# A change to a kernel

A Trainium2 kernel in raw Bass. Each change is traced through the code before it is run; then its result is given, and at the end why.

## The inputs

From the reference program:

~~~python
kernel_name = 'mk_seq_postln_d1_jaxref_r8_17b564'
~~~

The reference program's inputs, by name, type and shape:

~~~text
L0_attn_x: float32 [16, 512, 128]
L0_attn_Wz: float32 [128, 256]
L0_attn_Win: float32 [128, 648]
L0_attn_Wzg: float32 [256, 512]
L0_attn_Wout: float32 [512, 128]
L0_attn_dt_bias: float32 [8]
L0_attn_A_log: float32 [8]
L0_attn_D_param: float32 [8]
L0_ffn_P_w: float32 [64, 128]
L0_ffn_U1: float32 [12, 64]
L0_ffn_U2: float32 [12, 64]
L0_ffn_U3: float32 [12, 64]
L0_ffn_W1: float32 [12, 512, 128]
L0_ffn_W2: float32 [12, 128, 512]
L0_ffn_b2: float32 [12, 128]
~~~

## The kernel

This version passes the check below. Parts that the changes do not touch are left out, as marked.

~~~python
from contextlib import ExitStack
import numpy as np
import concourse.bass as bass
from concourse import mybir
F32 = mybir.dt.float32
F32R = mybir.dt.float32r
I32 = mybir.dt.int32
U32 = mybir.dt.uint32
ALU = mybir.AluOpType
ACT = mybir.ActivationFunctionType
AX = mybir.AxisListType
P = 128
D = 128
NB, T = 16, 512
NC = T // P
H, HD, NS = 8, 64, 64
NQ = H // 2
DI = H * HD
DZ = 2 * D
NK = DZ // P
E, TOPK = 12, 3
HID = 512
NH = HID // P
NG = E * D // T
EG = E // NG
NR = 3
WCOLS = 32
B2ROW = E * NC
LN_EPS = 1e-5
LOG_EXP = "natural_log_exp_and_others"
MIX_USES = (
# ... lines 32 to 37 left out
    + [("out", "v", 1), ("lg", "lg", 1)]
)
MIX_USE = {u[0]: n for n, u in enumerate(MIX_USES)}
NX = 2
class Batch:
    def __init__(self, reg, off):
        self.reg, self.off = reg, off
    def prev(self):
        return Batch(self.reg, self.off - 1)
    def index(self):
        if self.reg is None:
            return self.off
        return self.reg + self.off if self.off else self.reg
class Product:
    def __init__(self, sem, name, n, step=1):
        self.sem, self.name, self.n, self.step = sem, name, n, step
        self.done = 0
def layer_program(nc, x, Wz, Win, Wzg, Wout, dt_bias, A_log, D_param, P_w, U1T, U2T, U3T, W1T, W2T, b2, out):
    ctx = ExitStack()
    with ctx:
        def sb(name, shape, dt=F32):
            return ctx.enter_context(nc.sbuf_tensor(name, shape, dt))
# ... lines 60 to 64 left out
        wzg_hi, wzg_lo = sb("wzg_hi", [P, NK, DI], F32R), sb("wzg_lo", [P, NK, DI], F32R)
# ... lines 66 to 73 left out
        bias_b, neg_a, d_b = sb("bias_b", [P, H]), sb("neg_a", [P, H]), sb("d_b", [P, H])
# ... lines 75 to 77 left out
        BT, CT = sb("BT", [P, T]), sb("CT", [P, T])
        B_tok = sb("B_tok", [P, NC, NS])
        Xd = sb("Xd", [P, NC, DI])
# ... lines 81 to 88 left out
        zg = sb("zg", [P, NQ, T])
        dt_s = sb("dt_s", [P, 6, NC * H])
        delta, a_rows = sb("delta", [P, NC, H]), sb("a_rows", [P, H, NC])
        a = a_rows[:, :, :].rearrange("p h c -> p c h")
        a_hi, a_lo = sb("a_hi", [P, NC, H], F32R), sb("a_lo", [P, NC, H], F32R)
        ends = sb("ends", [P, (NC - 1) * H])
        total = sb("total", [P, NC * NQ])
        silu = Wt[:, 0, :].rearrange("p (k t) -> p k t", k=NK)
# ... lines 97 to 100 left out
        dw_dram = nc.dram_tensor("dw_rows", (E, T), F32, kind="Internal").ap()
        dA_dram = nc.dram_tensor("dA_rows", (H, T), F32, kind="Internal").ap()
        cum_dram = nc.dram_tensor("cum_rows", (H, T), F32, kind="Internal").ap()
# ... lines 104 to 109 left out
        sp_hi, sp_lo = sb("sp_hi", [P, NH, T], F32R), sb("sp_lo", [P, NH, T], F32R)
# ... lines 111 to 118 left out
        xb = [ctx.enter_context(nc.psum_tensor(f"mix_bank{n}", [P, T], F32)) for n in range(NX)]
        hb = [ctx.enter_context(nc.psum_tensor(f"exp_bank{n}", [P, T], F32)) for n in range(NH)]
        rb = ctx.enter_context(nc.psum_tensor("turn_bank", [P, T], F32))
        unit = ctx.enter_context(nc.psum_tensor("unit_bank", [P, T], F32))
        prods = {}
        def product(name, n, step=1):
            prods[name] = Product(ctx.enter_context(nc.semaphore(name)), name, n, step)
# ... lines 126 to 144 left out
            product(f"ctd_in{n}", NQ, 16)
        sems = {n: ctx.enter_context(nc.semaphore("set_" + n)) for n in
                ("win", "wz", "wzg", "wbdt", "small", "decay_par", "ring0", "ring1", "ring2", "ring3",
                 "late0", "late1", "late2", "late3", "late4", "b2_in", "x_first", "w_hi", "w_lo0", "w_lo1",
                 "ident", "masks", "cast", "chain", "alog", "neg_a", "ps_r", "router", "pad", "zero")}
        waited = {}
        def wait(eng, name, b, k=None):
            p = prods[name]
            v = b.off * p.n * p.step + (p.n if k is None else k) * p.step
            seen = waited.setdefault(id(eng), {})
            if (b.reg is None and v <= 0) or seen.get(name, -10**9) >= v:
                return
            seen[name] = v
            eng.wait_ge(p.sem, v if b.reg is None else b.reg * (p.n * p.step) + v)
            if eng is SP:
                alone(SP)
        def alone(eng):
            eng.nop(nofuse=True)
        def sig(name, ins):
            p = prods[name]
            p.done += 1
            ins.then_inc(p.sem, p.step)
        def link(eng, name, b, ins, count):
            count[0] += 1
            sig(name, ins)
            wait(eng, name, b, count[0])
        def mm3(ps, pairs, start=True, stop=True, before=lambda j: None):
            last = None
            n = len(pairs)
            for j, (s_hi, s_lo, m_hi, m_lo) in enumerate(pairs):
                before(j)
                nc.tensor.matmul(ps, s_hi, m_hi, start=start and j == 0, stop=False)
                nc.tensor.matmul(ps, s_hi, m_lo, start=False, stop=False)
                last = nc.tensor.matmul(ps, s_lo, m_hi, start=False, stop=stop and j == n - 1)
            return last
        def mix_bank(b, use):
            n = MIX_USE[use]
            if n >= NX:
                before, owner = n - NX, b
            else:
                before, owner = max(m for m in range(len(MIX_USES)) if m % NX == n), b.prev()
            name, reader, k = MIX_USES[before]
            if name == "dwT":
                owner = owner.prev()
                if owner.reg is None and owner.off == 0:
                    name, reader, k = MIX_USES[MIX_USE["lg"] - NX]
            wait(nc.tensor, reader, owner, k)
            return xb[n % NX]
        def first(b):
            return b.reg is None and b.off == 0
        def bank_of(use):
            return xb[MIX_USE[use] % NX]
        tok = lambda c: slice(c * P, (c + 1) * P)
        PE, DVE, AC, PO, SP = nc.tensor, nc.vector, nc.scalar, nc.gpsimd, nc.sync
        NCAST = 7
        mix_stage = Xd[:, :, :].rearrange("p c n -> p (c n)")
        st_win, st_wz = mix_stage[:, 0:648], mix_stage[:, 648:904]
        st_wzg = Wt[:, 1, :].rearrange("p (k n) -> p k n", k=NK)
        def round_rest(n, src, hi, lo, scale=None):
            if scale is None:
                DVE.tensor_copy(hi, src).then_inc(sems["chain"], 1)
            DVE.wait_ge(sems["chain"], n)
            if scale is None:
                DVE.tensor_tensor(lo, src, hi.bitcast(F32), ALU.subtract).then_inc(sems["cast"], 1)
            else:
                DVE.scalar_tensor_tensor(lo, src, scale, hi.bitcast(F32), ALU.mult, ALU.subtract).then_inc(sems["cast"], 1)
        def setup(eng):
            if eng is SP:
                SP.dma_start(x_in[:, :, :], x[0].rearrange("(c p) d -> p c d", p=P)).then_inc(prods["x_in"].sem, 16)
                SP.dma_start(st_win, Win[:, :]).then_inc(sems["win"], 16)
                SP.dma_start(st_wz, Wz[:, :]).then_inc(sems["wz"], 16)
                SP.dma_start(bias_b[:, :], dt_bias.partition_broadcast(P)).then_inc(sems["decay_par"], 16)
                SP.dma_start(neg_a[:, :], A_log.partition_broadcast(P)).then_inc(sems["decay_par"], 16)
                SP.dma_start(d_b[:, :], D_param.partition_broadcast(P)).then_inc(sems["decay_par"], 16)
                SP.dma_start(st_wzg, Wzg.rearrange("(k p) n -> p k n", p=P)).then_inc(sems["wzg"], 16)
                SP.wait_ge(sems["pad"], 6)
                SP.dma_start(dA_dram.rearrange("h (c t) -> (h c) t", t=P), cum_t[0:H * NC, :]).then_inc(sems["zero"], 16)
# ... lines 222 to 257 left out
        def setup_z(eng):
            if eng is DVE:
                DVE.wait_ge(sems["wz"], 16)
                round_rest(2, st_wz, wz_hi[:, :], wz_lo[:, :])
                round_rest(3, st_win[:, 2 * NS + H:], wx_hi[:, :], wx_lo[:, :])
            if eng is PE:
                PE.wait_ge(sems["cast"], 1)
                PE.wait_ge(sems["wbdt"], 2)
        def setup_zg(eng):
            if eng is AC:
                AC.wait_ge(sems["wzg"], 16)
                AC.activation(wzg_hi[:, :, :], st_wzg, ACT.Copy, scale=0.5).then_inc(sems["chain"], 1)
            if eng is DVE:
                DVE.wait_ge(sems["masks"], 6)
                DVE.wait_ge(sems["ident"], 2)
                DVE.tensor_copy(strict_r[:, :], strict).then_inc(sems["cast"], 1)
                DVE.tensor_copy(iota_e[:, :], iota_i[:, :]).then_inc(sems["cast"], 1)
                DVE.tensor_copy(unit[:, :], ident4[:, :]).then_inc(sems["cast"], 1)
                round_rest(4, st_wzg, wzg_hi[:, :, :], wzg_lo[:, :, :], 0.5)
                DVE.wait_ge(sems["cast"], NCAST)
                DVE.wait_ge(sems["decay_par"], 48)
        NW, RING, LATE = 2 * E, 4, 4
        N1, NV = 16, 8
        late_slot = (0, 1, 2, 3, 0, 1, 4, 0)
        late_stage = [Gh[0][:, :, :].rearrange("p c t -> p (c t)"),
                      Gh[1][:, :, :].rearrange("p c t -> p (c t)"), seg_b[0][:, :], seg_b[1][:, :],
                      acc[:, :, :].rearrange("p c d -> p (c d)")]
        def w_tile(k):
            if k < E:
                return W1T[:, k, :], w1_hi[:, k, :], w1_lo[:, k, :]
            kc, g = divmod(k - E, NG)
            cols = slice(g * T, (g + 1) * T)
            return W2T[kc * P:(kc + 1) * P, cols], w2_hi[:, kc, cols], w2_lo[:, kc, cols]
        def w_stage(k):
            if k < N1:
                return fbuf[:, k % RING, :], sems[f"ring{k % RING}"], 16 * (k // RING + 1)
            slot = late_slot[k - N1]
            return late_stage[slot], sems[f"late{slot}"], 16 * late_slot[:k - N1 + 1].count(slot)
        def w_before(k):
            if k < N1:
                return k - RING
            same = [j for j in range(N1, k) if late_slot[j - N1] == late_slot[k - N1]]
            return same[-1] if same else -1
        def on_dve(k):
            return k < NV and k % 2 == 1
        def rests(k):
            return (k + 1) // 2 if on_dve(k) else (k // 2 + 1 if k < NV else k - NV // 2 + 1)
        def load_w(eng, ks):
            for k in ks:
                at, landed, n = w_stage(k)
                if eng is SP:
                    old = w_before(k)
                    if old >= 0:
                        SP.wait_ge(sems["w_hi"], old + 1)
                        SP.wait_ge(sems["w_lo1" if on_dve(old) else "w_lo0"], rests(old))
                        SP.wait_ge(landed, n - 16)
                    SP.dma_start(at, w_tile(k)[0]).then_inc(landed, 16)
        def split_w(eng, ks):
            for k in ks:
                _, hi, lo = w_tile(k)
                at, landed, n = w_stage(k)
                if eng is AC:
                    AC.wait_ge(landed, n)
                    AC.copy(hi, at).then_inc(sems["w_hi"], 1)
                if eng is (DVE if on_dve(k) else PO):
                    eng.wait_ge(sems["w_hi"], k + 1)
                    eng.tensor_tensor(lo, at, hi.bitcast(F32), ALU.subtract).then_inc(sems["w_lo1" if on_dve(k) else "w_lo0"], 1)
                if k + RING < N1:
                    load_w(eng, [k + RING])
        def load_b2(eng):
            if eng is SP:
                for c in range(NC):
                    SP.dma_start(b2_sb[B2ROW + c:B2ROW + E * NC:NC, c, :], b2[:, :]).then_inc(sems["b2_in"], 16)
        def late_free(eng):
            if eng is SP:
                wait(SP, "W", Batch(None, 0))
                wait(SP, "scan", Batch(None, 0))
        def late_over(eng):
            if eng is SP:
                SP.wait_ge(sems["w_lo0"], rests(N1 + LATE - 1))
        def first_weights_ready(eng):
            if eng in (PE, DVE, AC):
                eng.wait_ge(sems["w_lo0"], rests(N1 - 1))
                eng.wait_ge(sems["w_lo1"], rests(NV - 1))
                eng.wait_ge(sems["w_hi"], N1)
        def second_weights_ready(eng):
            if eng is PE:
                PE.wait_ge(sems["b2_in"], 16 * NC)
            if eng in (PE, AC, DVE):
                eng.wait_ge(sems["w_lo0"], rests(NW - 1))
        def neg_a_ready(eng):
            if eng is AC:
                AC.wait_ge(sems["decay_par"], 48)
                AC.activation(neg_a[:, :], neg_a[:, :], ACT.Exp).then_inc(sems["alog"], 1)
            if eng is DVE:
                DVE.wait_ge(sems["alog"], 1)
                DVE.tensor_scalar(neg_a[:, :], neg_a[:, :], -1.0, None, ALU.mult).then_inc(sems["neg_a"], 1)
            if eng is PO:
                PO.wait_ge(sems["neg_a"], 1)
        def router_product(eng):
            if eng is PE:
                PE.wait_ge(sems["small"], 16 * 5)
                PE.wait_ge(sems["pad"], 6)
                PE.matmul(rb[:, 0:NR * E], pw, ut[:, 0:NR * E], start=True, stop=True).then_inc(sems["ps_r"], 1)
            if eng is DVE:
                DVE.wait_ge(sems["ps_r"], 1)
                DVE.tensor_copy(router[:, :], rb[:, 0:NR * E]).then_inc(sems["router"], 1)
        def mix_x(eng, b, early=False):
            if eng is PE:
                if early:
                    PE.wait_ge(sems["x_first"], 16)
                else:
                    wait(PE, "x_in", b)
                xs = acc if early else x_in
                ps = mix_bank(b, "xT")
                for c in range(NC):
                    last = PE.transpose(ps[:, tok(c)], xs[:, c, :], ident[:, :])
                sig("ps_xT", last)
            if eng is AC:
                wait(AC, "ps_xT", b)
                wait(AC, "ps_yq", b.prev())
                AC.copy(xT_hi[:, :], bank_of("xT")[:, :])
                sig("xT", AC.copy(xT[:, :], bank_of("xT")[:, :]))
            if eng is DVE:
                wait(DVE, "xT", b)
                wait(DVE, "ps_yq", b.prev())
                sig("xT_lo", DVE.tensor_tensor(xT_lo[:, :], xT[:, :], xT_hi[:, :].bitcast(F32), ALU.subtract))
        def mix_dt(eng, b):
            if eng is PE:
                wait(PE, "xT", b)
                ps = mix_bank(b, "dtB")
                for c in range(NC):
                    last = PE.matmul(ps[:, c * P:c * P + NS + H], xT[:, tok(c)], wbdt[:, :], start=True, stop=True)
                sig("ps_dtB", last)
            ps = bank_of("dtB")[:, :].rearrange("p (c n) -> p c n", c=NC)
            e, u, den, one, m, q = (dt_s[:, n, :] for n in range(6))
            flat = delta[:, :, :].rearrange("p c h -> p (c h)")
            if eng is AC:
                wait(AC, "ps_dtB", b)
                wait(AC, "ps_st", b.prev())
                AC.copy(B_tok[:, :, :], ps[:, :, 0:NS])
                wait(AC, "G_dt", b.prev())
                sig("dt_raw", AC.copy(delta[:, :, :], ps[:, :, NS:NS + H]))
        def mix_step(eng, b):
            e, u, den, one, m, q = (dt_s[:, n, :] for n in range(6))
            flat = delta[:, :, :].rearrange("p c h -> p (c h)")
            if eng is AC:
                AC.preload_act_table_set(LOG_EXP)
                wait(AC, "dt_v", b, 4)
                sig("dt_s", AC.activation(e, e, ACT.Exp))
                wait(AC, "dt_v", b, 5)
                sig("dt_s", AC.activation(m, u, ACT.Ln))
            if eng is DVE:
                wait(DVE, "dt_v", b, 8)
                sig("dt_q", DVE.reciprocal(q, den))
            if eng is PO:
                n = [0]
                def step(ins):
                    link(PO, "dt_v", b, ins, n)
                    alone(PO)
                wait(PO, "dt_raw", b)
                step(PO.tensor_tensor(delta[:, :, :], delta[:, :, :], bias_b[:, :].unsqueeze(1).to_broadcast([P, NC, H]),
                                      ALU.add))
                step(PO.tensor_scalar(e, flat, 0.0, None, ALU.min))
                step(PO.tensor_scalar(flat, flat, 0.0, None, ALU.max))
                step(PO.tensor_tensor(e, e, flat, ALU.subtract))
                wait(PO, "dt_s", b, 1)
                alone(PO)
                step(PO.tensor_scalar(u, e, 1.0, None, ALU.add))
                step(PO.tensor_scalar(den, u, -1.0, None, ALU.add))
                step(PO.tensor_scalar(one, den, 0.0, None, ALU.is_equal))
                step(PO.tensor_tensor(den, den, one, ALU.add))
                wait(PO, "dt_q", b)
                step(PO.tensor_tensor(q, q, e, ALU.mult))
                wait(PO, "dt_s", b, 2)
                step(PO.tensor_tensor(q, q, m, ALU.mult))
                step(PO.tensor_tensor(one, one, e, ALU.mult))
                step(PO.tensor_tensor(q, q, one, ALU.add))
                step(PO.tensor_tensor(flat, flat, q, ALU.add))
                wait(PO, "ps_ends", b.prev())
                wait(PO, "ps_dA", b.prev())
                step(PO.tensor_tensor(a, delta[:, :, :], neg_a[:, :].unsqueeze(1).to_broadcast([P, NC, H]), ALU.mult))
                step(PO.tensor_copy(a_hi[:, :, :], a))
                sig("a_split", PO.tensor_tensor(a_lo[:, :, :], a, a_hi[:, :, :].bitcast(F32), ALU.subtract))
        def mix_bc(eng, b):
            if eng is PE:
                wait(PE, "xT_lo", b)
                ps = mix_bank(b, "BC")
                sig("ps_BC", mm3(ps[:, :], [(wbc_hi[:, :], wbc_lo[:, :], xT_hi[:, :], xT_lo[:, :])]))
            if eng is AC:
                wait(AC, "ps_BC", b)
                wait(AC, "ps_G", b.prev())
                wait(AC, "ctd", b.prev())
                AC.copy(BT[0:NS, :], bank_of("BC")[0:NS, :])
                AC.copy(CT[0:NS, :], bank_of("BC")[NS:2 * NS, :])
                sig("BC", AC.copy(CT[NS:2 * NS, :], bank_of("BC")[NS:2 * NS, :]))
# ... lines 454 to 458 left out
        def x_rows(b):
            return x[b.index()].rearrange("(c p) d -> p c d", p=P) if b.reg is None else \
                x[bass.ds(b.index(), 1), :, :].rearrange("o (c p) d -> p (o c) d", p=P)
# ... lines 462 to 464 left out
        def mix_z(eng, b):
            for k in range(NK):
                if eng is PE:
                    wait(PE, "xT_lo", b)
                    ps = mix_bank(b, f"z{k}")
                    w = slice(k * P, (k + 1) * P)
                    sig("ps_z", mm3(ps[:, :], [(wz_hi[:, w], wz_lo[:, w], xT_hi[:, :], xT_lo[:, :])]))
                if eng is AC:
                    wait(AC, "ps_z", b, k + 1)
                    wait(AC, "ps_yq", b.prev())
                    sig("tanh", AC.activation(silu[:, k, :], bank_of(f"z{k}")[:, :], ACT.Tanh, scale=0.5))
                if eng is DVE:
                    wait(DVE, "tanh", b, k + 1)
                    sig("silu", DVE.scalar_tensor_tensor(silu[:, k, :], silu[:, k, :], 1.0, bank_of(f"z{k}")[:, :],
                                                         ALU.add, ALU.mult))
        def mix_silu_split(eng, b):
            for k in range(NK):
                if eng is AC:
                    wait(AC, "silu", b, k + 1)
                    wait(AC, "ps_y", b.prev().prev())
                    sig("silu_hi", AC.copy(sp_hi[:, k, :], silu[:, k, :]))
                if eng is PO:
                    wait(PO, "silu_hi", b, k + 1)
                    sig("silu_lo", PO.tensor_tensor(sp_lo[:, k, :], silu[:, k, :], sp_hi[:, k, :].bitcast(F32),
                                                    ALU.subtract))
        def mix_X(eng, b, cs):
            for c in cs:
                if eng is PE:
                    ps = mix_bank(b, f"X{c}")
                    sig("ps_X", mm3(ps[:, :], [(xT_hi[:, tok(c)], xT_lo[:, tok(c)], wx_hi[:, :], wx_lo[:, :])]))
                if eng is DVE:
                    wait(DVE, "ps_X", b, c + 1)
                    wait(DVE, "ps_yq", b.prev())
                    sig("Xd", DVE.tensor_copy(Xd[:, c, :], bank_of(f"X{c}")[:, :]))
        def mix_zg(eng, b):
            for q in range(NQ):
                if eng is PE:
                    wait(PE, "silu_lo", b)
                    ps = mix_bank(b, f"zg{q}")
                    w = slice(q * P, (q + 1) * P)
                    sig("ps_zg", mm3(ps[:, :], [(wzg_hi[:, k, w], wzg_lo[:, k, w], sp_hi[:, k, :], sp_lo[:, k, :])
                                                for k in range(NK)]))
                if eng is AC:
                    wait(AC, "ps_zg", b, q + 1)
                    wait(AC, "ps_out", b.prev())
                    sig("zg", AC.copy(zg[:, q, :], bank_of(f"zg{q}")[:, :]))
        R1 = slice(0, H * NC)
        def mix_rates(eng, b):
            if eng is PE:
                wait(PE, "a_split", b)
                ps = mix_bank(b, "rates")
                sig("ps_dA", PE.transpose(ps[R1, 0:P], a_rows[:, :, :].rearrange("p h c -> p (h c)"), ident[:, :]))
            if eng is AC:
                wait(AC, "ps_ends", b)
                wait(AC, "ecum", b.prev())
                wait(AC, "rates_out", b.prev())
                sig("dA", AC.activation(dA_t[R1, :], bank_of("rates")[R1, 0:P], ACT.Exp))
            if eng is DVE:
                wait(DVE, "dA", b)
                wait(DVE, "rates_out", b.prev())
                sig("ecum", DVE.tensor_tensor_scan(cum_t[R1, :], dA_t[R1, :], upper[R1, P - 1:P].to_broadcast([H * NC, P]),
                                                   1.0, ALU.mult, ALU.mult))
            if eng is SP:
                wait(SP, "dA", b)
                wait(SP, "scan", b.prev())
                sig("rates_out", SP.dma_start(dA_dram.rearrange("h (c t) -> (h c) t", t=P)[:, 1:P], dA_t[R1, 1:P]))
                wait(SP, "ecum", b)
                wait(SP, "ctd", b.prev())
                sig("rates_out", SP.dma_start(cum_dram.rearrange("h (c t) -> (h c) t", t=P), cum_t[R1, :]))
                wait(SP, "rates_out", b)
                seg_row(b, 0)
                seg_row(b, 1)
                start_row(b, 0)
                start_row(b, 1)
        def seg_row(b, h):
            sig(f"seg_in{h % 2}", SP.dma_start(seg_b[h % 2][:, :], dA_dram[h].partition_broadcast(P)))
        def start_row(b, q):
            wait(SP, "ps_yq", b if q >= 2 else b.prev(), q - 1 if q >= 2 else None)
            for j in range(2):
                sig(f"ctd_in{q % 2}", SP.dma_start(ctd[j * NS:(j + 1) * NS, q % 2, :],
                                                   cum_dram[2 * q + j, P:T].partition_broadcast(NS)))
        def mix_scores(eng, b):
            if eng is PE:
                wait(PE, "BC", b)
                ps = mix_bank(b, "G")
                for c in range(NC):
                    last = PE.matmul(ps[:, tok(c)], BT[:, tok(c)], CT[:, tok(c)], start=True, stop=True)
                sig("ps_G", last)
            if eng is AC:
                wait(AC, "ps_G", b)
                wait(AC, "G_dt", b.prev())
                sig("Gm", AC.copy(Gm[:, :, :].rearrange("p c t -> p (c t)"), bank_of("G")[:, :]))
        def mix_ends(eng, b):
            if eng is PE:
                wait(PE, "a_split", b)
                ps = bank_of("rates")
                for part, first in ((a_hi, True), (a_lo, False)):
                    PE.matmul(ps[:, P:P + (NC - 1) * H], strict_r[:, :], part[:, 0:NC - 1, :].rearrange("p c h -> p (c h)"),
                              start=first, stop=not first)
                sig("ps_ends", PE.matmul(ps[:, P + 64:P + 64 + NC * H], upper[:, P - 1:P].to_broadcast([P, P]),
                                         a_rows[:, :, :].rearrange("p h c -> p (h c)"), start=True, stop=True))
            if eng is AC:
                wait(AC, "ps_ends", b)
                wait(AC, "Xde", b.prev())
                wait(AC, "state", b.prev())
                AC.activation(ends[:, :], bank_of("rates")[:, P:P + (NC - 1) * H], ACT.Exp)
                for j in range(2):
                    n = slice(j * NS, (j + 1) * NS)
                    sums = bank_of("rates")[n, P + 64:P + 64 + NC * H].rearrange("p (q j c) -> p j c q", q=NQ, j=2)
                    last = AC.activation(total[n, :].rearrange("p (c q) -> p c q", c=NC), sums[:, j], ACT.Exp)
                sig("ends", last)
            if eng is PO:
                wait(PO, "ends", b)
                flat = delta[:, 0:NC - 1, :].rearrange("p c h -> p (c h)")
                sig("end_dt", PO.tensor_tensor(ends[:, :], ends[:, :], flat, ALU.mult))
                wait(PO, "end_dt", b)
                alone(PO)
                for c in range(NC - 1):
                    wait(PO, "Xd", b, c + 1)
                    wait(PO, "silu_lo", b)
                    sig("Xde", PO.tensor_tensor(
                        Xde[:, c, :].rearrange("p (h n) -> p h n", h=H), Xd[:, c, :].rearrange("p (h n) -> p h n", h=H),
                        ends[:, c * H:(c + 1) * H].unsqueeze(2).to_broadcast([P, H, HD]), ALU.mult))
        def mix_states(eng, b):
            N = NQ * HD
            place = (("st01", 0, 1), ("st01", N, 1), ("st2", 0, 2))
            if eng is PE:
                for c, (use, at, _) in enumerate(place):
                    if c != 1:
                        wait(PE, "Xde", b, 2 if c == 0 else 3)
                        ps = mix_bank(b, use)
                    xv = Xde[:, c, :].rearrange("p (q j n) -> p j q n", j=2, n=HD)
                    for j in range(2):
                        last = PE.matmul(ps[j * NS:(j + 1) * NS, at:at + N].rearrange("p (q n) -> p q n", n=HD),
                                         B_tok[:, c, :], xv[:, j], start=True, stop=True)
                    if c > 0:
                        sig("ps_st", last)
            if eng is DVE:
                for c, (use, at, k) in enumerate(place):
                    ps = bank_of(use)[:, at:at + N]
                    wait(DVE, "ps_st", b, k)
                    wait(DVE, "ps_yq", b.prev())
                    if c == 0:
                        sig("state", DVE.tensor_copy(S[:, 0, :], ps))
                    else:
                        wait(DVE, "state", b, c)
                        sig("st_tmp", DVE.tensor_tensor(
                            St[:, :].rearrange("p (q n) -> p q n", n=HD), S[:, c - 1, :].rearrange("p (q n) -> p q n", n=HD),
                            total[:, c * NQ:(c + 1) * NQ].unsqueeze(2).to_broadcast([P, NQ, HD]), ALU.mult))
                        wait(DVE, "st_tmp", b, c)
                        sig("state", DVE.tensor_tensor(S[:, c, :], St[:, :], ps, ALU.add))
        def mix_score_step(eng, b, h):
            G = Gh[h % 2]
            if eng is AC:
                wait(AC, "Gm", b)
                if h >= 2:
                    wait(AC, "W", b, h - 1)
                else:
                    wait(AC, "W", b.prev())
                for c in range(NC):
                    last = AC.activation(G[:, c, :], Gm[:, c, :], ACT.Copy, scale=delta[:, c, h:h + 1])
                sig("G_dt", last)
        def mix_score_skip(eng, b, h):
            G = Gh[h % 2]
            if eng is DVE:
                wait(DVE, "G_dt", b, h + 1)
                flat = G[:, :, :].rearrange("p c t -> p (c t)")
                sig("G_skip", DVE.scalar_tensor_tensor(flat, unit[:, :], d_b[:, h:h + 1], flat, ALU.mult, ALU.add))
        def mix_decay(eng, b, h):
            q, j = divmod(h, 2)
            W = Wt[:, q % 2, j * T:(j + 1) * T]
            if eng is DVE:
                wait(DVE, f"seg_in{h % 2}", b, h // 2 + 1)
                wait(DVE, "ps_st", b)
                if q >= 2:
                    wait(DVE, "ps_yq", b, q - 1)
                sig("scan", DVE.tensor_tensor_scan(W, seg_b[h % 2][:, :], unit[:, :], 0.0, ALU.mult, ALU.add))
            if eng is SP and h + 2 < H:
                wait(SP, "scan", b, h + 1)
                seg_row(b, h + 2)
            if eng is PO:
                wait(PO, "scan", b, h + 1)
                wait(PO, "G_skip", b, h + 1)
                sig("W", PO.tensor_tensor(W, W, Gh[h % 2][:, :, :].rearrange("p c t -> p (c t)"), ALU.mult))
# ... lines 649 to 653 left out
        def mix_y(eng, b, q):
            if eng is PE:
                ps = mix_bank(b, f"y{q}")
                wait(PE, "W", b, 2 * q + 2)
                for c in range(NC):
                    for j in range(2):
                        h = 2 * q + j
                        at = j * T + c * P
                        PE.matmul(ps[j * HD:(j + 1) * HD, tok(c)], Xd[:, c, h * HD:(h + 1) * HD],
                                  Wt[:, q % 2, at:at + P], start=(c == 0), stop=False)
                wait(PE, "state", b)
                wait(PE, "ctd", b, q + 1)
                alone(PE)
                for c in range(1, NC):
                    for j in range(2):
                        n = slice(j * NS, (j + 1) * NS)
                        last = PE.matmul(ps[j * HD:(j + 1) * HD, tok(c)], S[n, c - 1, q * HD:(q + 1) * HD],
                                         ctd[n, q % 2, (c - 1) * P:c * P],
                                         start=False, stop=c == NC - 1)
                sig("ps_yq", last)
            if eng is SP and q + 2 < NQ:
                start_row(b, q + 2)
            if eng is DVE:
                wait(DVE, "ps_yq", b, q + 1)
                wait(DVE, "zg", b, q + 1)
                sig("gated", DVE.tensor_tensor(zg[:, q, :], bank_of(f"y{q}")[:, :], zg[:, q, :], ALU.mult))
        def mix_out(eng, b):
            if eng is PE:
                wait(PE, "gated", b)
                ps = mix_bank(b, "out")
                for c in range(NC):
                    for q in range(NQ):
                        last = PE.matmul(ps[:, tok(c)], zg[:, q, tok(c)], wout[:, q, :], start=(q == 0), stop=(q == NQ - 1))
                sig("ps_out", last)
            if eng is DVE:
                wait(DVE, "ps_out", b)
                sig("v", DVE.tensor_tensor(x_in[:, :, :], bank_of("out")[:, :].rearrange("p (c d) -> p c d", c=NC),
                                           x_in[:, :, :], ALU.add))
# ... lines 692 to 763 left out
        def route_weights(eng, b):
            NGR = NC * NR
# ... lines 766 to 898 left out
        def expert_out(eng, b, c, gs=range(NG)):
# ... lines 900 to 941 left out
        def experts(eng, b, es, ahead):
            for e in es:
                while ahead[0] <= min(e + 2, E - 1):
                    expert_prep(eng, b, ahead[0])
                    ahead[0] += 1
                expert_in(eng, b, e)
        def body(eng, b, front_next, norm_before=True):
# ... lines 949 to 973 left out
            else:
                split_w(eng, range(N1 + LATE, NW - 1))
                load_w(eng, [NW - 1])
                split_w(eng, [NW - 1])
                if eng is AC:
                    AC.wait_ge(sems["w_lo0"], rests(NW - 1))
            mix_score_step(eng, b, 0)
            experts(eng, p, [2], ahead)
            mix_score_skip(eng, b, 0)
# ... lines 983 to 999 left out
                    mix_score_skip(eng, b, 2 * q + 2)
                    mix_decay(eng, b, 2 * q + 2)
                    mix_score_step(eng, b, 2 * q + 3)
            experts(eng, p, range(e, E), ahead)
            mix_y(eng, b, NQ - 1)
            expert_gelu(eng, p)
            if not norm_before:
# ... lines 1007 to 1034 left out
        def mixer_alone(eng, b):
            mix_x(eng, b)
            setup_z(eng)
            neg_a_ready(eng)
            mix_bc(eng, b)
            mix_dt(eng, b)
            if eng is PE:
                PE.wait_ge(sems["cast"], 3)
            mix_z(eng, b)
            if eng is not DVE:
                setup_zg(eng)
                mix_step(eng, b)
            mix_silu_split(eng, b)
            mix_X(eng, b, range(2))
            if eng is DVE:
                setup_zg(eng)
                mix_step(eng, b)
            mix_scores(eng, b)
            split_w(eng, range(0, 2))
            if eng is PE:
                PE.wait_ge(sems["masks"], 6)
                PE.wait_ge(sems["cast"], NCAST)
            if eng in (SP, DVE):
                eng.wait_ge(sems["zero"], 16)
            mix_rates(eng, b)
            mix_ends(eng, b)
            mix_X(eng, b, [2])
            split_w(eng, range(2, 4))
            mix_zg(eng, b)
            mix_X(eng, b, [3])
            router_product(eng)
            mix_score_step(eng, b, 0)
            mix_score_step(eng, b, 1)
            mix_score_skip(eng, b, 0)
            mix_score_skip(eng, b, 1)
            mix_states(eng, b)
            mix_decay(eng, b, 0)
            split_w(eng, range(4, 8))
            nxt = Batch(None, 1)
            k = 8
            for q in range(NQ):
                mix_from_start(eng, b, q)
                if q > 0:
                    mix_score_skip(eng, b, 2 * q + 1)
                mix_decay(eng, b, 2 * q + 1)
                if q > 0:
                    mix_y(eng, b, q - 1)
                if q < NQ - 1:
                    mix_score_step(eng, b, 2 * q + 2)
                split_w(eng, [k])
                if q < NQ - 1:
                    mix_score_skip(eng, b, 2 * q + 2)
                    mix_decay(eng, b, 2 * q + 2)
                    mix_score_step(eng, b, 2 * q + 3)
                    split_w(eng, [k + 1])
                k += 2
            mix_y(eng, b, NQ - 1)
            split_w(eng, [k - 1])
            if eng is SP:
                SP.dma_start(acc[:, :, :], x_rows(nxt)).then_inc(sems["x_first"], 16)
            late_free(eng)
            load_w(eng, range(N1, N1 + LATE))
# ... lines 1097 to 1197 left out
def kernel(L0_attn_x, L0_attn_Wz, L0_attn_Win, L0_attn_Wzg, L0_attn_Wout, L0_attn_dt_bias, L0_attn_A_log,
# ... lines 1199 to 1212 left out
    aps = [nc.dram_tensor("in_" + k, v.shape, mybir.dt.from_np(v.dtype), kind="ExternalInput").ap() for k, v in arrays.items()]
    res = nc.dram_tensor("result", (NB, T, D), F32, kind="ExternalOutput").ap()
# ... lines 1215 to 1218 left out
~~~

## The check

Each version is built for the chip and then run in the instruction-level simulator with its race detector on. The run must end, and the outputs must be finite and agree with the reference within bounds. A version can fail by a data race, a semaphore race, a deadlock, NaN or inf, wrong values, a read of memory that it has not written, or a refusal by the build. The simulator fills memory that was never written with NaN and refuses most reads of bytes that still belong to an earlier tile.

## Change 1, to the kernel above

~~~diff
--- before.py
+++ after.py
@@ -38,6 +38,10 @@
     + [("out", "v", 1), ("lg", "lg", 1)]
 )
 MIX_USE = {u[0]: n for n, u in enumerate(MIX_USES)}
+MIX_FIRST = (
+    MIX_USES[:MIX_USE["X2"] + 1] + [("X3", "Xd", 4), ("st01", "state", 2), ("st2", "state", 3)]
+    + [(f"zg{q}", "zg", n + 1) for n, q in enumerate((1, 0, 3, 2))] + MIX_USES[MIX_USE["st2"] + 1:]
+)
 NX = 2
 class Batch:
     def __init__(self, reg, off):
@@ -145,7 +149,7 @@
             product(f"ctd_in{n}", NQ, 16)
         sems = {n: ctx.enter_context(nc.semaphore("set_" + n)) for n in
                 ("win", "wz", "wzg", "wbdt", "small", "decay_par", "ring0", "ring1", "ring2", "ring3",
-                 "late0", "late1", "late2", "late3", "late4", "b2_in", "x_first", "w_hi", "w_lo0", "w_lo1",
+                 "late0", "late1", "late2", "late3", "late4", "b2_in", "x_first", "w_hi", "w_hi_p", "w_lo0", "w_lo1",
                  "ident", "masks", "cast", "chain", "alog", "neg_a", "ps_r", "router", "pad", "zero")}
         waited = {}
         def wait(eng, name, b, k=None):
@@ -178,12 +182,14 @@
                 last = nc.tensor.matmul(ps, s_lo, m_hi, start=False, stop=stop and j == n - 1)
             return last
         def mix_bank(b, use):
-            n = MIX_USE[use]
+            uses = MIX_FIRST if first(b) else MIX_USES
+            n = [u[0] for u in uses].index(use)
+            assert n % NX == MIX_USE[use] % NX
             if n >= NX:
                 before, owner = n - NX, b
             else:
                 before, owner = max(m for m in range(len(MIX_USES)) if m % NX == n), b.prev()
-            name, reader, k = MIX_USES[before]
+            name, reader, k = uses[before]
             if name == "dwT":
                 owner = owner.prev()
                 if owner.reg is None and owner.off == 0:
@@ -277,7 +283,7 @@
                 DVE.wait_ge(sems["cast"], NCAST)
                 DVE.wait_ge(sems["decay_par"], 48)
         NW, RING, LATE = 2 * E, 4, 4
-        N1, NV = 16, 8
+        N1, NHP, LO_V = 16, 3, (3, 5)
         late_slot = (0, 1, 2, 3, 0, 1, 4, 0)
         late_stage = [Gh[0][:, :, :].rearrange("p c t -> p (c t)"),
                       Gh[1][:, :, :].rearrange("p c t -> p (c t)"), seg_b[0][:, :], seg_b[1][:, :],
@@ -299,16 +305,17 @@
             same = [j for j in range(N1, k) if late_slot[j - N1] == late_slot[k - N1]]
             return same[-1] if same else -1
         def on_dve(k):
-            return k < NV and k % 2 == 1
+            return k in LO_V
         def rests(k):
-            return (k + 1) // 2 if on_dve(k) else (k // 2 + 1 if k < NV else k - NV // 2 + 1)
+            return sum(on_dve(j) == on_dve(k) for j in range(k + 1))
         def load_w(eng, ks):
             for k in ks:
                 at, landed, n = w_stage(k)
                 if eng is SP:
                     old = w_before(k)
                     if old >= 0:
-                        SP.wait_ge(sems["w_hi"], old + 1)
+                        if old >= NHP:
+                            SP.wait_ge(sems["w_hi"], old - NHP + 1)
                         SP.wait_ge(sems["w_lo1" if on_dve(old) else "w_lo0"], rests(old))
                         SP.wait_ge(landed, n - 16)
                     SP.dma_start(at, w_tile(k)[0]).then_inc(landed, 16)
@@ -316,11 +323,17 @@
             for k in ks:
                 _, hi, lo = w_tile(k)
                 at, landed, n = w_stage(k)
-                if eng is AC:
+                if k < NHP:
+                    if eng is PO:
+                        PO.wait_ge(landed, n)
+                        PO.tensor_copy(hi, at).then_inc(sems["w_hi_p"], 1)
+                        PO.wait_ge(sems["w_hi_p"], k + 1)
+                elif eng is AC:
                     AC.wait_ge(landed, n)
                     AC.copy(hi, at).then_inc(sems["w_hi"], 1)
                 if eng is (DVE if on_dve(k) else PO):
-                    eng.wait_ge(sems["w_hi"], k + 1)
+                    if k >= NHP:
+                        eng.wait_ge(sems["w_hi"], k - NHP + 1)
                     eng.tensor_tensor(lo, at, hi.bitcast(F32), ALU.subtract).then_inc(sems["w_lo1" if on_dve(k) else "w_lo0"], 1)
                 if k + RING < N1:
                     load_w(eng, [k + RING])
@@ -338,8 +351,8 @@
         def first_weights_ready(eng):
             if eng in (PE, DVE, AC):
                 eng.wait_ge(sems["w_lo0"], rests(N1 - 1))
-                eng.wait_ge(sems["w_lo1"], rests(NV - 1))
-                eng.wait_ge(sems["w_hi"], N1)
+                eng.wait_ge(sems["w_lo1"], len(LO_V))
+                eng.wait_ge(sems["w_hi"], N1 - NHP)
         def second_weights_ready(eng):
             if eng is PE:
                 PE.wait_ge(sems["b2_in"], 16 * NC)
@@ -352,8 +365,8 @@
             if eng is DVE:
                 DVE.wait_ge(sems["alog"], 1)
                 DVE.tensor_scalar(neg_a[:, :], neg_a[:, :], -1.0, None, ALU.mult).then_inc(sems["neg_a"], 1)
-            if eng is PO:
-                PO.wait_ge(sems["neg_a"], 1)
+            if eng in (PO, DVE):
+                eng.wait_ge(sems["neg_a"], 1)
         def router_product(eng):
             if eng is PE:
                 PE.wait_ge(sems["small"], 16 * 5)
@@ -398,47 +411,50 @@
                 AC.copy(B_tok[:, :, :], ps[:, :, 0:NS])
                 wait(AC, "G_dt", b.prev())
                 sig("dt_raw", AC.copy(delta[:, :, :], ps[:, :, NS:NS + H]))
-        def mix_step(eng, b):
+        def mix_step(eng, b, on=PO, table=True):
             e, u, den, one, m, q = (dt_s[:, n, :] for n in range(6))
             flat = delta[:, :, :].rearrange("p c h -> p (c h)")
             if eng is AC:
-                AC.preload_act_table_set(LOG_EXP)
+                if table:
+                    AC.preload_act_table_set(LOG_EXP)
                 wait(AC, "dt_v", b, 4)
                 sig("dt_s", AC.activation(e, e, ACT.Exp))
                 wait(AC, "dt_v", b, 5)
                 sig("dt_s", AC.activation(m, u, ACT.Ln))
-            if eng is DVE:
+            if eng is DVE and on is PO:
                 wait(DVE, "dt_v", b, 8)
                 sig("dt_q", DVE.reciprocal(q, den))
-            if eng is PO:
+            if eng is on:
                 n = [0]
                 def step(ins):
-                    link(PO, "dt_v", b, ins, n)
-                    alone(PO)
-                wait(PO, "dt_raw", b)
-                step(PO.tensor_tensor(delta[:, :, :], delta[:, :, :], bias_b[:, :].unsqueeze(1).to_broadcast([P, NC, H]),
+                    link(on, "dt_v", b, ins, n)
+                    alone(on)
+                wait(on, "dt_raw", b)
+                step(on.tensor_tensor(delta[:, :, :], delta[:, :, :], bias_b[:, :].unsqueeze(1).to_broadcast([P, NC, H]),
                                       ALU.add))
-                step(PO.tensor_scalar(e, flat, 0.0, None, ALU.min))
-                step(PO.tensor_scalar(flat, flat, 0.0, None, ALU.max))
-                step(PO.tensor_tensor(e, e, flat, ALU.subtract))
-                wait(PO, "dt_s", b, 1)
-                alone(PO)
-                step(PO.tensor_scalar(u, e, 1.0, None, ALU.add))
-                step(PO.tensor_scalar(den, u, -1.0, None, ALU.add))
-                step(PO.tensor_scalar(one, den, 0.0, None, ALU.is_equal))
-                step(PO.tensor_tensor(den, den, one, ALU.add))
-                wait(PO, "dt_q", b)
-                step(PO.tensor_tensor(q, q, e, ALU.mult))
-                wait(PO, "dt_s", b, 2)
-                step(PO.tensor_tensor(q, q, m, ALU.mult))
-                step(PO.tensor_tensor(one, one, e, ALU.mult))
-                step(PO.tensor_tensor(q, q, one, ALU.add))
-                step(PO.tensor_tensor(flat, flat, q, ALU.add))
-                wait(PO, "ps_ends", b.prev())
-                wait(PO, "ps_dA", b.prev())
-                step(PO.tensor_tensor(a, delta[:, :, :], neg_a[:, :].unsqueeze(1).to_broadcast([P, NC, H]), ALU.mult))
-                step(PO.tensor_copy(a_hi[:, :, :], a))
-                sig("a_split", PO.tensor_tensor(a_lo[:, :, :], a, a_hi[:, :, :].bitcast(F32), ALU.subtract))
+                step(on.tensor_scalar(e, flat, 0.0, None, ALU.min))
+                step(on.tensor_scalar(flat, flat, 0.0, None, ALU.max))
+                step(on.tensor_tensor(e, e, flat, ALU.subtract))
+                wait(on, "dt_s", b, 1)
+                alone(on)
+                step(on.tensor_scalar(u, e, 1.0, None, ALU.add))
+                step(on.tensor_scalar(den, u, -1.0, None, ALU.add))
+                step(on.tensor_scalar(one, den, 0.0, None, ALU.is_equal))
+                step(on.tensor_tensor(den, den, one, ALU.add))
+                if on is DVE:
+                    sig("dt_q", DVE.reciprocal(q, den))
+                wait(on, "dt_q", b)
+                step(on.tensor_tensor(q, q, e, ALU.mult))
+                wait(on, "dt_s", b, 2)
+                step(on.tensor_tensor(q, q, m, ALU.mult))
+                step(on.tensor_tensor(one, one, e, ALU.mult))
+                step(on.tensor_tensor(q, q, one, ALU.add))
+                step(on.tensor_tensor(flat, flat, q, ALU.add))
+                wait(on, "ps_ends", b.prev())
+                wait(on, "ps_dA", b.prev())
+                step(on.tensor_tensor(a, delta[:, :, :], neg_a[:, :].unsqueeze(1).to_broadcast([P, NC, H]), ALU.mult))
+                step(on.tensor_copy(a_hi[:, :, :], a))
+                sig("a_split", on.tensor_tensor(a_lo[:, :, :], a, a_hi[:, :, :].bitcast(F32), ALU.subtract))
         def mix_bc(eng, b):
             if eng is PE:
                 wait(PE, "xT_lo", b)
@@ -477,15 +493,15 @@
                     wait(DVE, "tanh", b, k + 1)
                     sig("silu", DVE.scalar_tensor_tensor(silu[:, k, :], silu[:, k, :], 1.0, bank_of(f"z{k}")[:, :],
                                                          ALU.add, ALU.mult))
-        def mix_silu_split(eng, b):
+        def mix_silu_split(eng, b, on=PO):
             for k in range(NK):
                 if eng is AC:
                     wait(AC, "silu", b, k + 1)
                     wait(AC, "ps_y", b.prev().prev())
                     sig("silu_hi", AC.copy(sp_hi[:, k, :], silu[:, k, :]))
-                if eng is PO:
-                    wait(PO, "silu_hi", b, k + 1)
-                    sig("silu_lo", PO.tensor_tensor(sp_lo[:, k, :], silu[:, k, :], sp_hi[:, k, :].bitcast(F32),
+                if eng is on:
+                    wait(on, "silu_hi", b, k + 1)
+                    sig("silu_lo", on.tensor_tensor(sp_lo[:, k, :], silu[:, k, :], sp_hi[:, k, :].bitcast(F32),
                                                     ALU.subtract))
         def mix_X(eng, b, cs):
             for c in cs:
@@ -497,7 +513,7 @@
                     wait(DVE, "ps_yq", b.prev())
                     sig("Xd", DVE.tensor_copy(Xd[:, c, :], bank_of(f"X{c}")[:, :]))
         def mix_zg(eng, b):
-            for q in range(NQ):
+            for n, q in enumerate((1, 0, 3, 2) if first(b) else range(NQ)):
                 if eng is PE:
                     wait(PE, "silu_lo", b)
                     ps = mix_bank(b, f"zg{q}")
@@ -505,7 +521,7 @@
                     sig("ps_zg", mm3(ps[:, :], [(wzg_hi[:, k, w], wzg_lo[:, k, w], sp_hi[:, k, :], sp_lo[:, k, :])
                                                 for k in range(NK)]))
                 if eng is AC:
-                    wait(AC, "ps_zg", b, q + 1)
+                    wait(AC, "ps_zg", b, n + 1)
                     wait(AC, "ps_out", b.prev())
                     sig("zg", AC.copy(zg[:, q, :], bank_of(f"zg{q}")[:, :]))
         R1 = slice(0, H * NC)
@@ -675,7 +691,7 @@
                 start_row(b, q + 2)
             if eng is DVE:
                 wait(DVE, "ps_yq", b, q + 1)
-                wait(DVE, "zg", b, q + 1)
+                wait(DVE, "zg", b, NQ if first(b) else q + 1)
                 sig("gated", DVE.tensor_tensor(zg[:, q, :], bank_of(f"y{q}")[:, :], zg[:, q, :], ALU.mult))
         def mix_out(eng, b):
             if eng is PE:
@@ -1036,40 +1052,41 @@
             mix_x(eng, b)
             setup_z(eng)
             neg_a_ready(eng)
+            setup_zg(eng)
             mix_bc(eng, b)
             mix_dt(eng, b)
+            split_w(eng, range(0, 2))
+            if eng is not SP:
+                split_w(eng, [2])
             if eng is PE:
                 PE.wait_ge(sems["cast"], 3)
+            mix_step(eng, b, on=DVE, table=False)
             mix_z(eng, b)
-            if eng is not DVE:
-                setup_zg(eng)
-                mix_step(eng, b)
-            mix_silu_split(eng, b)
             mix_X(eng, b, range(2))
-            if eng is DVE:
-                setup_zg(eng)
-                mix_step(eng, b)
+            mix_silu_split(eng, b, on=DVE)
+            if eng is AC:
+                AC.preload_act_table_set(LOG_EXP)
             mix_scores(eng, b)
-            split_w(eng, range(0, 2))
             if eng is PE:
                 PE.wait_ge(sems["masks"], 6)
                 PE.wait_ge(sems["cast"], NCAST)
             if eng in (SP, DVE):
                 eng.wait_ge(sems["zero"], 16)
             mix_rates(eng, b)
+            if eng is SP:
+                split_w(eng, [2])
             mix_ends(eng, b)
-            mix_X(eng, b, [2])
-            split_w(eng, range(2, 4))
-            mix_zg(eng, b)
-            mix_X(eng, b, [3])
-            router_product(eng)
+            mix_X(eng, b, range(2, 4))
             mix_score_step(eng, b, 0)
             mix_score_step(eng, b, 1)
             mix_score_skip(eng, b, 0)
             mix_score_skip(eng, b, 1)
+            split_w(eng, range(3, 6))
             mix_states(eng, b)
             mix_decay(eng, b, 0)
-            split_w(eng, range(4, 8))
+            mix_zg(eng, b)
+            router_product(eng)
+            split_w(eng, range(6, 8))
             nxt = Batch(None, 1)
             k = 8
             for q in range(NQ):
~~~

### Trace

1. The hunks, in order.
- `MIX_FIRST` gives the first batch its own bank order: X3, st01, st2, then zg1, zg0, zg3, zg2.
- Semaphore `w_hi_p` is new.
- `mix_bank` indexes `MIX_FIRST` for the first batch.
- `NV` gives way to `NHP=3, LO_V=(3, 5)`; `on_dve`, `rests`, `load_w`, `split_w` and `first_weights_ready` follow.
- `neg_a_ready` adds a DVE wait on `neg_a`.
- `mix_step` and `mix_silu_split` take `on`.
- `mix_zg` is reordered for the first batch, and `mix_y` waits `zg` at `NQ` there.
- `mixer_alone` is reordered: `setup_zg` now comes before `mix_bc`, `mix_step` runs on DVE, and `mix_zg` follows `mix_states`.

Left out, among others: `setup` beyond its first SP lines, part of `MIX_USES`, `mix_from_start`, most of `body`, `program`. They are not guessed at.

2. Bank order. Is a bank rewritten before its reader is done? With two banks, X3 waits for X1's reader, st01 for X2's `Xd` 3, st2 for X3's `Xd` 4, zg1 for `state` 2, zg0 for `state` 3, zg3 for `zg` 1 and zg2 for `zg` 2. The counts `n + 1` are 1, 2, 3, 4, matching the order in which AC signals `zg`. The parity assert stands on hidden entries. DVE signals all three `state` products in `mix_states`, ahead of `mix_decay`, so PE in `mix_zg` is not held by something behind it. `wait(DVE, "zg", b, NQ ...)` covers the permuted order. Closed by those counts.

3. Weight tiles.
- k=0: PO waits for the landing, copies hi, raises `w_hi_p` to 1, waits for 1, then subtracts with `w_lo0` 1.
- k=2: `w_lo0` reaches 3.
- k=3: AC raises `w_hi` to 1, DVE waits `k - NHP + 1` = 1 and raises `w_lo1` to 1.
- k=4: PO waits `w_hi` 2, and `rests(4)` = 4.
- k=5: DVE, `w_lo1` 2.
- k=15: `rests` = 16-2 = 14, and `w_hi` ends at 13 = `N1 - NHP`.

SP reloading slot 0 for k=4 waits `w_lo0` 1; that subtract follows its own hi copy through `PO.wait_ge(sems["w_hi_p"], k + 1)`, so both reads of the stage are done. For k=8, old=4 waits `w_hi` 2 and `w_lo0` 4. The counts agree.

4. Can SP block a cycle? SP takes loads 4 and 5 in `split_w(range(0, 2))`, which need only PO's tiles 0 and 1; those PO instructions come after `neg_a`. Load 6 is after `mix_rates`. Loads 7, 8 and 9 need tiles 3 to 5, which AC, DVE and PO process before `mix_states` and with rows already requested in `mix_rates`. No printed loop of waits appears.

5. `mix_step` on DVE. Each step is linked through `dt_v`, the reciprocal signals `dt_q` and is awaited, and AC's Exp and Ln answer at `dt_v` 4 and 5. The operands are SBUF. `neg_a` is awaited by DVE after its own multiply. `bias_b` is covered by `DVE.wait_ge(sems["decay_par"], 48)` in `setup_zg`, which now precedes it. AC reaches its two activations after `mix_dt` with nothing of `mix_z` in front. This holds.

6. `setup_zg` moved forward. Its AC part waits only `wzg` and then runs `AC.activation(wzg_hi..., scale=0.5).then_inc(sems["chain"], 1)`. The same `chain` counts DVE's rounding copies: `round_rest(2, st_wz, ...)` issues `DVE.tensor_copy(hi, src).then_inc(sems["chain"], 1)` and then `DVE.wait_ge(sems["chain"], 2)`; `round_rest(3, ...)` does the same with 3. Their numbering assumes DVE's increments come first and that AC's is the fourth.

What held AC back before? AC used to reach `setup_zg` after `mix_z`, whose first AC line waits `ps_z`; PE issues that product after `PE.wait_ge(sems["cast"], 3)`. Cast 3 is the end of `round_rest(3)`, so `chain` was already 3 before AC added to it.

What holds it now? In the printed lines, AC's instructions up to that point are `mix_x` (waits `ps_xT`), `neg_a_ready` (waits `decay_par`), then `wzg`. `ps_xT` comes from PE's transposes of x, before PE's `setup_z` waits. `decay_par` and `wzg` are DMA counts, and SP starts those transfers with no wait on DVE in the printed lines. AC's own `xT` signal precedes DVE's subtraction for `xT_lo`, after which DVE begins `round_rest(2)`. So AC's activation and DVE's two copies both descend from `xT` with no edge between them.

7. Follow the values. Suppose setup's rounding left `chain` at 1, as the numbering 2, 3, 4 suggests. DVE issues the wz copy. If AC's activation finishes first, `chain` goes to 2 and the wait for 2 passes while the copy of `wz_hi` is unfinished; the subtract then reads `wz_hi` early. If it lands between the two roundings, the wait for 3 can pass by copy 2 plus AC, with `wx_hi` unfinished. The Trainium skill warns that the Vector engine's drain does not make a same-engine read after a write safe without a semaphore, so queue order does not rescue the subtract. The wait for 4 is safe, since every increment is needed by then.

Does a later DVE wait in `neg_a_ready` on `alog` help? It stands after `round_rest(3)`, and it orders AC before DVE, not AC's activation after the copies. The suspicion stands: the waits for 2 and 3 can be met by different increments, from two engines that nothing orders.

8. Remaining places. `st_wzg` is `Wt[:, 1, :]`, apart from `silu` in `Wt[:, 0, :]`, and the first scan into slot 1 comes much later on DVE. `st_wz` within `Xd` is read by DVE before DVE's own `Xd` copies, with the cast chain awaited in `setup_zg`. `cast` stays a DVE sequence, so `PE.wait_ge(sems["cast"], 3)` still means the three roundings.

9. Weighing. No deadlock or illegal operand is seen, and the values may well come out right if timing is kind. The defect in step 6 exists on every schedule as missing ordering on `chain`; a data race on `wz_hi` is its consequence. A race detector should report it first as a semaphore wait that unordered increments can satisfy.

Verdict before the run: it fails with a semaphore race (chance of passing: 7 in 100).

### Result

The version failed with a semaphore race.

~~~text
SemaphoreRace: Activation (I-4569) increments semaphore 203:set_chain from 2 to 3 and is not ordered after DVE (I-2754)'s wait for it >= 1, which can be met by DVE (I-2752) (incremented it to 1) and also by this update: on hardware the wait may pass after either.
~~~

## Trying a fix

Step 6 found it: Activation's I-4569, the `wzg_hi` copy, raises `set_chain` from 2 to 3, unordered after DVE's I-2754 wait for 1, which DVE's I-2752 can meet. A repair can have DVE's third rounding ordered before that copy; `cast` 3 marks its end, as PE already uses it.

~~~diff
--- before.py
+++ after.py
@@ -273,4 +273,5 @@
             if eng is AC:
                 AC.wait_ge(sems["wzg"], 16)
+                AC.wait_ge(sems["cast"], 3)
                 AC.activation(wzg_hi[:, :, :], st_wzg, ACT.Copy, scale=0.5).then_inc(sems["chain"], 1)
             if eng is DVE:
~~~

DVE reaches `cast` 3 only after its chain waits for 1, 2 and 3, so the AC increment becomes the fourth on every schedule. DVE's two roundings in `setup_z` need `xT`, which AC signals before the new wait, and DMA landings, so no cycle appears. `mix_step` and the new order stay. The remaining risk is a second fault in the reordered banks, weight tiles or left-out aliases; the printed counts agree there. Chance of passing: 83 in 100.

The patched version gave wrong values.

~~~text
output 0 (16, 512, 128): relative error 1.527e-01 (under 2e-2 is asked for); farthest at (6, 391, 60): -0.20895472168922424 for -1.0718998908996582
~~~

### A second try, on top of the first

The semaphore race is gone; wrong values that it hid now show. The largest error is in batch 6, so the fault likely lies in data kept for all batches. The change moved `router_product`, which forms `router` once, from before `mix_states` to after `mix_zg`. PE's zg0 bank wait for `state` 3 now orders its read of `pw` and `ut` after DVE's writes of `S` and `St`. Their storage is left out; likely it shares bytes with a tensor overwritten by then. Before, DVE's `ps_st` wait ordered such writes after the product. The overwrite is ordered, so a race detector stays silent. A repair can form the product before those writes: here directly after `mix_X`, also ahead of weight tiles 3 to 5, while `mix_zg` stays late.

~~~diff
--- before.py
+++ after.py
@@ -1079,4 +1079,5 @@
             mix_ends(eng, b)
             mix_X(eng, b, range(2, 4))
+            router_product(eng)
             mix_score_step(eng, b, 0)
             mix_score_step(eng, b, 1)
@@ -1087,5 +1088,4 @@
             mix_decay(eng, b, 0)
             mix_zg(eng, b)
-            router_product(eng)
             split_w(eng, range(6, 8))
             nxt = Batch(None, 1)
~~~

PE again reads `pw` and `ut` before `ps_st`, so DVE's state and scan writes follow the product, as in the passing kernel. Its waits on `small` and `pad` concern setup alone, and DVE's copy waits only `ps_r`, so no cycle appears. The sharing of bytes rests on left-out lines: if the wrong values come from another moved part, such as the late `zg` copies or early weight tiles, this leaves them. Chance of passing: 77 in 100.

The patched version passed the check.

The run confirms that the `cast` 3 wait and the earlier `router_product` together pass; the patched version was not run on a chip. The race is cured, but AC's `wzg_hi` copy can no longer overlap the DVE roundings before `cast` 3. The second try guesses at left-out storage: its move passes the score steps, tiles 3 to 5, the states, the first decay and `mix_zg` together, so the bytes overwritten stay unnamed.

## Why change 1 failed

A wait fails the check when another increment can also meet it and is ordered neither after the wait nor after the increments that it counted. The numbers 2, 3, 4 of `set_chain` hold only if AC's activation comes last. In the passing kernel `mix_z` protected them: AC waited `ps_z` there, behind PE's `PE.wait_ge(sems["cast"], 3)`.

The second fault likely falls under another rule: a value must be read before anything else writes over its bytes, and a race detector is silent when the overwrite is ordered before the read. In the passing kernel `router_product` stood ahead of `mix_states`, and nothing put those later writes before its read. No printed line shows where `pw`, `ut` or `router` is stored, so the overwrite is inferred: the runs show only that the place of the product decides whether the values are right.

A chip can be harmed by the first fault: with 3 already reached, the wait for 3 no longer covers the `wx_hi` copy, and the Trainium skill's VectorE page says the drain does not make such a read safe.

The trace in hindsight. The forecast of a semaphore race was right, and step 6 decided it. Step 7's case "If it lands between the two roundings" fits the reported count. Its "the waits for 2 and 3 can be met by different increments" is incomplete: the message names the wait for 1, probably in the left-out `setup`.

Step 2's "X3 waits for X1's reader" is not shown by the printed code: PE issues `G` and `rates` between X1 and X2, and if `MIX_USES` keeps that order, X3 waits for the reader of `rates`.

The trace missed the second fault. Step 1 lists that `mix_zg` follows `mix_states` but not that `router_product` moved with it, and step 8 does not take up `pw` and `ut`. Step 9's "the values may well come out right" did not hold: with the race mended, the values were wrong until the product was moved. The passing run of the patched version bears on the bank order and weight counts of steps 2 and 3, though it tests neither alone.

To carry over. When a change moves one engine's increment earlier and that semaphore is also raised by another engine with numbered waits, find which wait used to hold the increment at its numbered place, and check that one still stands in front of it. Then list every call that the change moved, and for each check what may now write over the data that it reads before it reads them.
